# A change to a kernel

A Trainium2 kernel in raw Bass. Each change is traced through the code before it is run; then its result is given, and at the end why.

## The inputs

From the reference program:

~~~python
kernel_name = 'mk_gnn_ffn_d1_gnn_r8_e6b54f'
_drawn_inputs = setup_inputs
def setup_inputs(seed: int=0):
    np.random.seed(seed)
    _w = jnp.asarray
    def _rec_inputs():
        import jax
        import jax.numpy as jnp
        _gk = jax.random.key(seed)
        x = -0.0006008 + 1.001 * jax.random.normal(jax.random.fold_in(_gk, 1), (6250, 256), jnp.float32)
        src = jax.random.randint(jax.random.fold_in(_gk, 2), (100000,), 0, 6250, jnp.int32)
        dst = jax.random.randint(jax.random.fold_in(_gk, 3), (100000,), 0, 6250, jnp.int32)
        _o = jnp.argsort(dst, stable=True)
        src = src[_o]
        dst = dst[_o]
        return (x, src, dst)
    x, src, dst = _rec_inputs()
    def _L0_gnn_setup():
        import jax, jax.numpy as jnp
        import numpy as np
        N_NODES = 1250
        N_EDGES = 40000
        D_IN = 256
        D_OUT = 256
        key = jax.random.key(seed)
        k1, k2, k3, k4 = jax.random.split(key, 4)
        x = jax.random.normal(k1, (N_NODES, D_IN), dtype=jnp.float32)
        edge_index = jax.random.randint(k2, (2, N_EDGES), 0, N_NODES, dtype=jnp.int64)
        weight = jax.random.normal(k3, (2 * D_IN, D_OUT), dtype=jnp.float32) / np.sqrt(2 * D_IN)
        bias = jax.random.normal(k4, (D_OUT,), dtype=jnp.float32)
        return {'x': x, 'edge_index': edge_index, 'weight': weight, 'bias': bias}
    _L0_gnn_all = _L0_gnn_setup()
    _L0_gnn_in = {k: v for k, v in _L0_gnn_all.items() if k in ('weight', 'bias')}
    del _L0_gnn_all
    def _L0_ffn_setup():
        import math
        import jax, jax.numpy as jnp
        import numpy as np
        CAPACITY_FACTOR = 1.25
        key = jax.random.key(seed)
        ks = jax.random.split(key, 5)
        B, L, D, F, E = (8, 1024, 256, 1024, 8)
        h = jax.random.normal(ks[0], (B, L, D), dtype=jnp.float32)
        gate_w = jax.random.normal(ks[1], (D, E), dtype=jnp.float32) * 0.02
        gate_b = jnp.zeros((E,), dtype=jnp.float32)
        w1 = jax.random.normal(ks[2], (E, D, F), dtype=jnp.float32) * (1.0 / math.sqrt(D))
        b1 = jnp.zeros((E, F), dtype=jnp.float32)
        w2 = jax.random.normal(ks[3], (E, F, D), dtype=jnp.float32) * (1.0 / math.sqrt(F))
        b2 = jnp.zeros((E, D), dtype=jnp.float32)
        return {'h': h, 'gate_w': gate_w, 'gate_b': gate_b, 'w1': w1, 'b1': b1, 'w2': w2, 'b2': b2}
    _L0_ffn_all = _L0_ffn_setup()
    _L0_ffn_in = {k: v for k, v in _L0_ffn_all.items() if k in ('gate_w', 'gate_b', 'w1', 'b1', 'w2', 'b2')}
    del _L0_ffn_all
    return {'x': x, 'src': src, 'dst': dst, 'L0_gnn_weight': _L0_gnn_in['weight'], 'L0_gnn_bias': _L0_gnn_in['bias'], 'L0_ffn_gate_w': _L0_ffn_in['gate_w'], 'L0_ffn_gate_b': _L0_ffn_in['gate_b'], 'L0_ffn_w1': _L0_ffn_in['w1'], 'L0_ffn_b1': _L0_ffn_in['b1'], 'L0_ffn_w2': _L0_ffn_in['w2'], 'L0_ffn_b2': _L0_ffn_in['b2']}
def setup_inputs(seed=0):
    import zlib
    import numpy as np
    out = dict(_drawn_inputs(seed))
    spreads = {'L0_ffn_gate_b': (0.0, 0.1), 'L0_ffn_b1': (0.0, 0.8), 'L0_ffn_b2': (0.0, 0.8)}
    factors = {}
    for name, (base, spread) in spreads.items():
        noise = np.random.default_rng([zlib.crc32(name.encode()), seed]).standard_normal(out[name].shape)
        drawn = base * np.exp(spread * noise) if base else spread * noise
        out[name] = jnp.asarray(drawn.astype(out[name].dtype))
    for name, factor in factors.items():
        out[name] = (out[name] * factor).astype(out[name].dtype)
    return out
~~~

## The kernel

This version passes the check below. Parts that the changes do not touch are left out, as marked.

~~~python
import numpy as np
import concourse.bass as bass
from concourse import mybir
from contextlib import ExitStack
FP32 = mybir.dt.float32
BF16 = mybir.dt.bfloat16
I32 = mybir.dt.int32
I16 = mybir.dt.int16
ALU = mybir.AluOpType
ACT = mybir.ActivationFunctionType
AX = mybir.AxisListType.X
P = 128
N = 6250
D = 256
E_EDGES = 100000
NB = -(-N // P)
LAST = N - (NB - 1) * P
TQ = 4
QE = TQ * P
QH = 98
NQ = 2 * QH
QS = 4
FULLQ = E_EDGES // QE
TAIL = E_EDGES - FULLQ * QE
PAD_DST = 16383
NPART = 3
XG = 7
NG = NB // XG
EX = 8
F = 1024
JF = F // P
KD = D // P
CAP = -(-5 * N // (4 * EX))
CH = -(-CAP // P)
SLOTS = CH * P
ROW = 260
C_OFF, C_RSTD, C_GATE, C_NODE = D, D + 1, D + 2, D + 3
EPS = 1e-5
AW = D + 1
TRIPS = NQ // QS
C0 = EX
TABW = 2 * TRIPS + 6
NSLOTS = 2 * TRIPS + EX * CH + 6
RV = EX + 1
DISP_ROWS = EX * SLOTS + P
FAR = 1 << 20
def gnn_moe_layer(nc, x, src, dst, gnn_w, gnn_b, gate_w, gate_b, w1, b1, w2, b2, out):
    ds = bass.ds
    parts_d = nc.dram_tensor("parts_d", (N, NPART * D), BF16, kind="Internal").ap()
    disp_d = nc.dram_tensor("disp_d", (DISP_ROWS, ROW), FP32, kind="Internal").ap()
    ctx = ExitStack()
    with ctx:
        def sb(name, shape, dt):
            return ctx.enter_context(nc.sbuf_tensor(name, shape, dt))
        def pb(name, shape):
            return ctx.enter_context(nc.psum_tensor(name, shape, FP32))
        def sem(name):
            return ctx.enter_context(nc.semaphore(name))
        w1_sb = sb("w1_sb", [P, KD, EX * F], FP32)
        w2_sb = sb("w2_sb", [P, JF, EX * D], FP32)
        acc = sb("acc", [P, NB * AW], FP32)
# ... lines 62 to 68 left out
        tri = sb("tri", [P, P], BF16)
        ones = sb("ones", [P, P], BF16)
# ... lines 71 to 83 left out
        qtab = sb("qtab", [1, NQ + QS, 2], I16)
# ... lines 85 to 89 left out
        seen = sb("seen", [P, EX], FP32)
# ... lines 91 to 94 left out
        row = sb("row", [P, ROW], FP32)
        slot = sb("slot", [P, 1], I32)
        left_i = sb("left_i", [1, EX], I32)
        sm = sb("sm", [P, 32], FP32)
        g8 = sb("g8", [P, 8, EX], FP32)
        hot = sb("hot", [P, EX], BF16)
# ... lines 101 to 103 left out
        b2_b = sb("b2_b", [P, D], FP32)
# ... lines 105 to 110 left out
        def carve(flat, at, n):
            return flat[:, at:at + n]
        XW = XG * D
# ... lines 114 to 134 left out
        ps_b = pb("ps_b", [P, 512])
        ps_h = pb("ps_h", [P, F])
# ... lines 137 to 168 left out
        acc_done = sem("acc_done")
# ... lines 170 to 174 left out
        cat_ready = sem("cat_ready")
# ... lines 176 to 187 left out
        logit_ps = sem("logit_ps")
        logit_ready = sem("logit_ready")
        exp_ready = sem("exp_ready")
        hot_ready = sem("hot_ready")
        count_ps = sem("count_ps")
        row_ready = sem("row_ready")
        x1_out = sem("x1_out")
        disp_out = sem("disp_out")
# ... lines 196 to 198 left out
        ys_in = sem("ys_in")
        xc_ready = sem("xc_ready")
        xc_ps = sem("xc_ps")
        xct_ready = sem("xct_ready")
        hid_ps = sem("hid_ps")
        hid_ready = sem("hid_ready")
        hidt_ps = sem("hidt_ps")
        hidt_ready = sem("hidt_ready")
        y_ready = sem("y_ready")
        res_ready = sem("res_ready")
        res_out = sem("res_out")
        block = ctx.enter_context(nc.Block())
        def chunks(t):
            return t - (C0 - 1)
        @block.sync
        def _(sp):
            def load_x(g):
                blocks = XG if g < NG - 1 else XG - 1
                sp.dma_start(xin[g % 3][:, 0:blocks * D].rearrange("p (b d) -> p b d", d=D),
                             x[ds(g * (XG * P), blocks * P), :].rearrange("(b p) d -> p b d", p=P)
                             ).then_inc(xin_in[g % 3], 16)
                if g == NG - 1:
                    sp.dma_start(xin[g % 3][0:LAST, (XG - 1) * D:XG * D], x[(NB - 1) * P:N, :]
                                 ).then_inc(xin_in[g % 3], 16)
            def store_parts(g, s, blocks):
                sp.dma_start(parts_d[ds(g * (XG * P), blocks * P), :].rearrange("(b p) d -> p b d", p=P),
                             parts[s][:, 0:blocks * NPART * D].rearrange("p (b d) -> p b d", d=NPART * D)
                             ).then_inc(parts_out[s], 16)
# ... lines 227 to 260 left out
            def load_weights(e, half):
                if half == 0:
                    for k in range(KD):
                        sp.dma_start(w1_sb[:, k, ds(e * F, F)],
                                     w1[ds(e, 1), k * P:(k + 1) * P, :].rearrange("e p f -> p (e f)")
                                     ).then_inc(weights_in, 16)
                else:
                    for j in range(0, JF, 4):
                        sp.dma_start(w2_sb[:, j:j + 4, ds(e * D, D)],
                                     w2[ds(e, 1), j * P:(j + 4) * P, :].rearrange("e (j p) f -> p (e j) f", p=P)
                                     ).then_inc(weights_in, 16)
# ... lines 272 to 274 left out
            def next_block(t, known):
                if known is None:
                    sp.load([blk2], ntab[0:1, ds(t, 1)])
                    return sp.snap(sp.snap(blk2, min_val=0, max_val=NB - 2) * P)
                return known * P
            def load_node(t, known=None, rows=P):
                b = next_block(t, known)
                if not isinstance(t, int):
                    sp.wait_ge(xb_free, t)
                sp.dma_start(xb[0:rows, :], x[ds(b, rows), :]).then_inc(xb_in, 16)
            def load_xs(t):
                sp.sem_inc(sp_turn, 1)
                sp.load(code, ctab[0:1, ds(t, 1), :])
                sp.dma_start(xs[:, :], disp_d[ds(sp.snap(code[0], min_val=0, max_val=EX * SLOTS), P), :]
                             ).then_inc(xs_in, 16)
            def load_ys(t):
                sp.load(code, ctab[0:1, ds(t, 1), :])
                first = sp.snap(code[0], min_val=0, max_val=EX * SLOTS)
                e = sp.snap(code[1], min_val=0, max_val=EX - 1)
                if not isinstance(t, int):
                    sp.wait_ge(res_out, 16 * chunks(t))
                sp.dma_start(ys[:, :], disp_d[ds(first, P), :]).then_inc(ys_in, 16)
                sp.dma_start(b2_b[:, :], b2[ds(e, 1), :].to_broadcast((P, D))).then_inc(ys_in, 16)
            def trip(t, node=True, chunk=True, known=None, rows=P, next_known=None, next_rows=P, next_node=True,
                     weights=False):
                if weights:
                    load_weights(t, 0)
                if node:
                    if known is None:
                        sp.load([blk], ntab[0:1, ds(t, 1)])
                    b = sp.snap(sp.snap(blk, min_val=0, max_val=NB - 2) * P) if known is None else known * P
                    sp.wait_ge(x1_ready, t + 1)
                    sp.dma_start(out[ds(b, rows), :], row[0:rows, 0:D]).then_inc(x1_out, 16)
                    if next_node:
                        load_node(t + 1, next_known, next_rows)
                if weights:
                    load_weights(t, 1)
                if chunk:
                    sp.wait_ge(code_ready, chunks(t))
                    sp.wait_ge(xc_ready, chunks(t))
                    if node:
                        sp.sem_inc(sp_turn, 1)
                        sp.wait_ge(disp_out, 16 * t)
                        sp.wait_ge(x1_out, 16 * t)
                    load_xs(t + 1)
                    load_ys(t)
# ... lines 321 to 351 left out
        def _(pool):
# ... lines 353 to 387 left out
            AC = NB * AW // NG
# ... lines 389 to 402 left out
            def gather(t, k, half):
                free = pool.snap((t * QS + k) * TQ + 2 * half + 2)
                turn = pool.snap(t * QS + (k + 1))
                pool.wait_ge(idx_ready, turn)
                pool.wait_ge(ring_free, free)
                pool.sem_inc(pool_turn, 1)
                for j in (2 * half, 2 * half + 1):
                    pool.indirect_dma_start(
                        ring[:, (k % 2) * TQ + j, :], None, parts_d[:, :],
                        bass.IndirectOffsetOnAxis(ap=idx[:, k * TQ + j:k * TQ + j + 1], axis=0)
                    ).then_inc(gathered[(2 * k + half) % 4], 16)
            def dispatch(t, rows=P):
                pool.wait_ge(row_ready, t + 1)
                pool.sem_inc(pool_turn, 1)
                pool.indirect_dma_start(
                    disp_d[:, :], bass.IndirectOffsetOnAxis(ap=slot[0:rows, 0:1], axis=0), row[0:rows, :], None,
                    bounds_check=EX * SLOTS - 1, oob_is_err=False).then_inc(disp_out, 16)
            def results(t):
                pool.wait_ge(res_ready, chunks(t))
                pool.sem_inc(pool_turn, 1)
                pool.indirect_dma_start(
                    out[:, :], bass.IndirectOffsetOnAxis(ap=node_i[:, 0:1], axis=0), ys[:, 0:D], None,
                    bounds_check=N - 1, oob_is_err=False).then_inc(res_out, 16)
            def trip(t, quads=True, node=True, chunk=True):
                for k in range(QS):
                    for half in range(2):
                        if quads:
                            gather(t, k, half)
                    if k == 2 and node:
                        dispatch(t)
                    if k == 3 and chunk:
                        results(t)
# ... lines 435 to 456 left out
        def _(act):
            def rsqrt_start(to, of, tmp):
                act.activation(tmp, of, ACT.Ln)
                act.drain()
                return act.activation(to, tmp, ACT.Exp, scale=-0.5)
# ... lines 462 to 482 left out
            last, end, t_reg = (act.alloc_register(n) for n in ("last_node_slot", "chunk_end", "slot"))
            def prepare_node(t, known=None):
                if known is None:
                    act.load([blk], ntab[0:1, ds(t, 1)])
                    known = act.snap(blk, min_val=0, max_val=NB - 2)
                act.wait_ge(xb_in, 16 * (t + 1))
                act.wait_ge(deg_ready, t + 1)
                act.activation(cat[:, 0:D], xb[:, :], ACT.Identity, scale=rstd1[:, ds(known, 1)],
                               bias=off1[:, ds(known, 1)])
                act.activation(cat[:, D:2 * D], acc[:, ds(known * AW, D)], ACT.Identity, scale=sm[:, 21:22]
                               ).then_inc(cat_ready, 1)
            def prepare_chunk():
                act.activation(hid[:, 0:D], xs[:, 0:D], ACT.Identity, scale=xs[:, C_RSTD:C_RSTD + 1],
                               bias=xs[:, C_OFF:C_OFF + 1]).then_inc(xc_ready, 1)
            def trip(t, node=True, chunk=True, next_node=True, next_known=None):
                c = chunks(t)
                if node:
                    act.wait_ge(cat_ps, t + 1)
                    act.activation(cat_t[:, :, :], ps_a[:, :, :], ACT.Copy).then_inc(catt_ready, 1)
                if chunk:
                    act.wait_ge(xc_ps, c)
                    act.activation(xc_t, ps_t[:, 0:KD, :], ACT.Copy).then_inc(xct_ready, 1)
                    act.load(code, ctab[0:1, ds(t, 1), :])
                    e = act.snap(code[1], min_val=0, max_val=EX - 1)
                if node:
                    act.wait_ge(z_ready, t + 1)
                    act.activation(hid_t[:, KD:2 * KD, :], ps_a[:, 0:KD, :], ACT.Square,
                                   accum_out=sm[:, 0:1])
                    act.drain()
                    rsqrt_start(sm[:, 2:3], sm[:, 0:1], sm[:, 1:2]).then_inc(norm_ready, 1)
                if chunk:
                    for h in range(2):
                        act.wait_ge(hid_ps, 2 * c - 1 + h)
                        act.activation(hid[:, h * 512:(h + 1) * 512], ps_h[:, h * 512:(h + 1) * 512],
                                       ACT.Copy).then_inc(hid_ready, 1)
                if chunk:
                    for h in range(2):
                        act.wait_ge(hidt_ps, 2 * c - 1 + h)
                        for j in range(h * 4, h * 4 + 4):
                            done = act.activation(hid_t[:, j, :], ps_t[:, j, :], ACT.Relu,
                                                  bias=b1_t[:, ds(e * JF + j, 1)])
                        done.then_inc(hidt_ready, 1)
                if node:
                    act.wait_ge(var2_ready, t + 1)
                    rsqrt_start(sm[:, 12:13], sm[:, 10:11], sm[:, 11:12]).then_inc(ln2_ready, 1)
                if node:
                    act.wait_ge(stat2_ready, t + 1)
                    act.activation(cat[:, D:2 * D], row[:, 0:D], ACT.Identity, scale=row[:, C_RSTD:C_RSTD + 1],
                                   bias=row[:, C_OFF:C_OFF + 1]).then_inc(xl_ready, 1)
                if node:
                    act.wait_ge(xl_ps, t + 1)
                    act.activation(cat_t[:, 0:KD, :], ps_a[:, 0:KD, :], ACT.Copy).then_inc(xlt_ready, 1)
                    act.wait_ge(logit_ready, t + 2)
                    act.activation(g8[:, 1, :], g8[:, 0, :], ACT.Exp, bias=sm[:, 16:17],
                                   accum_out=sm[:, 17:18]).then_inc(exp_ready, 1)
                    if next_node:
                        prepare_node(t + 1, next_known)
                if chunk:
                    act.wait_ge(xs_in, 16 * (c + 1))
                    prepare_chunk()
            prepare_node(0)
            with act.Fori(0, C0) as t:
                trip(t, chunk=False)
            act.wait_ge(xs_in, 16)
            prepare_chunk()
            with act.Fori(C0, TRIPS) as t:
                trip(t)
            act.load([last], ends[0:1, 0:1])
            act.reg_mov(t_reg, TRIPS)
            with act.While(lambda: act.snap(t_reg) + 1 < act.snap(last)):
                trip(act.snap(t_reg, min_val=0, max_val=TABW - 2))
                act.reg_add(t_reg, t_reg, 1)
            trip(act.snap(t_reg, min_val=0, max_val=TABW - 2), next_known=NB - 1)
            act.reg_add(t_reg, t_reg, 1)
            trip(act.snap(t_reg, min_val=0, max_val=TABW - 1), next_node=False)
            act.reg_add(t_reg, t_reg, 1)
            act.wait_ge(ends_ready, 1)
            act.load([end], ends[0:1, 1:2])
            with act.While(lambda: act.snap(t_reg) < act.snap(end)):
                trip(act.snap(t_reg, min_val=0, max_val=NSLOTS - 1), node=False)
                act.reg_add(t_reg, t_reg, 1)
        @block.tensor
        def _(pe):
# ... lines 566 to 614 left out
            def quad(t, k, between):
                pe.reg_mov(b, regs[2 * k])
                with pe.While(lambda: pe.snap(b) < pe.snap(regs[2 * k + 1])):
                    pe.wait_ge(sel_ready, pe.snap(n) + 1)
                    pe.wait_ge(acc_done, pe.snap(n) + 2)
                    visit(t, k, (k + 1) % 2, False)
                    pe.reg_add(n, n, 1)
                    pe.reg_add(b, b, 1)
                pe.wait_ge(sel_ready, pe.snap(n) + 1)
                pe.wait_ge(acc_done, pe.snap(n) + 1)
                visit(t, k, k % 2, True, between)
                pe.reg_add(n, n, 1)
            def trip(t, quads=True, node=True, chunk=True, alone=False):
                c = chunks(t)
                if chunk and not alone:
                    pe.load(code, ctab[0:1, ds(t, 1), :])
                    e = pe.snap(code[1], min_val=0, max_val=EX - 1)
                def cat_transposes():
                    pe.wait_ge(cat_ready, t + 1)
                    pe.wait_ge(logit_ready, t + 1)
                    for k in range(2 * KD):
                        last_ = pe.transpose(ps_a[:, k, :], cat[:, k * P:(k + 1) * P], ident[:, :])
                    last_.then_inc(cat_ps, 1)
                def xc_transposes():
                    pe.wait_ge(xc_ready, c)
                    for k in range(KD):
                        last_ = pe.transpose(ps_t[:, k, :], hid[:, k * P:(k + 1) * P], ident[:, :])
                    last_.then_inc(xc_ps, 1)
                def linear(h):
                    if h == 0:
                        pe.wait_ge(catt_ready, t + 1)
                    for k in (2 * h, 2 * h + 1):
                        last_ = pe.matmul(ps_a[:, 0:KD, :], cat_t[:, k, :], gw_sb[:, k, :],
                                          start=(k == 0), stop=(k == 2 * KD - 1))
                    if h == 1:
                        last_.then_inc(z_ready, 1)
                def up(h):
                    if h == 0:
                        if node:
                            pe.wait_ge(row_ready, t + 1)
                        pe.wait_ge(xct_ready, c)
                    for k in range(KD):
                        last_ = pe.matmul(ps_h[:, h * 512:(h + 1) * 512], xc_t[:, k, :],
                                          w1_sb[:, k, ds(e * F + h * 512, 512)],
                                          start=(k == 0), stop=(k == KD - 1))
                    last_.then_inc(hid_ps, 1)
                def hid_transposes(h):
                    pe.wait_ge(hid_ready, 2 * c - 1 + h)
                    for j in range(h * 4, h * 4 + 4):
                        last_ = pe.transpose(ps_t[:, j, :], hid[:, j * P:(j + 1) * P], ident[:, :])
                    last_.then_inc(hidt_ps, 1)
                def down(js):
                    for j in js:
                        if j == 0:
                            pe.wait_ge(res_ready, c)
                        if j % 4 == 0:
                            pe.wait_ge(hidt_ready, 2 * c - 1 + j // 4)
                        last_ = pe.matmul(ps_b[:, 0:D], hid_t[:, j, :], w2_sb[:, j, ds(e * D, D)],
                                          start=(j == 0), stop=(j == JF - 1))
                    if js[-1] == JF - 1:
                        last_.then_inc(y_ready, 1)
                def xl_transposes():
                    pe.wait_ge(xl_ready, t + 1)
                    for k in range(KD):
                        last_ = pe.transpose(ps_a[:, k, :], cat[:, D + k * P:D + (k + 1) * P], ident[:, :])
                    last_.then_inc(xl_ps, 1)
                def gate():
                    pe.wait_ge(xlt_ready, t + 1)
                    for k in range(KD):
                        last_ = pe.matmul(ps_a[:, 3, 0:EX], cat_t[:, k, :], gatew_sb[:, k, :],
                                          start=(k == 0), stop=(k == KD - 1))
                    last_.then_inc(logit_ps, 1)
                def counts(rows=P):
                    pe.wait_ge(hot_ready, t + 1)
                    pe.matmul(ps_h[:, 0:EX], tri[0:rows, :], hot[0:rows, :], start=True, stop=True)
                    pe.matmul(ps_h[:, EX:2 * EX], ones[0:rows, :], hot[0:rows, :],
                              start=True, stop=True).then_inc(count_ps, 1)
                if alone:
                    return counts(LAST)
                def steps(*parts_):
                    def run():
                        for on, f, *args in parts_:
                            if on:
                                f(*args)
                    return run
                plan = [[steps(), steps((node, cat_transposes), (chunk, xc_transposes)), steps((node, counts)),
                         steps((node, linear, 0), (node, linear, 1))],
                        [steps((chunk, up, 0)), steps((chunk, up, 1)), steps(), steps()],
                        [steps((chunk, hid_transposes, 0)), steps((chunk, hid_transposes, 1)), steps(),
                         steps((chunk, down, (0, 1)))],
                        [steps((chunk, down, (2, 3))), steps((chunk, down, (4, 5))), steps((chunk, down, (6, 7))),
                         steps((node, xl_transposes), (node, gate))]]
                for k in range(QS):
                    if quads:
                        quad(t, k, plan[k])
                    else:
                        for step in plan[k]:
                            step()
                if quads:
                    pe.load(regs, qtab[0:1, ds(t * QS + QS, QS), :])
            pe.load(regs, qtab[0:1, 0:QS, :])
            with pe.Fori(0, C0) as t:
                trip(t, chunk=False)
            pe.wait_ge(weights_in, 16 * EX * (KD + JF // 4))
            with pe.Fori(C0, TRIPS) as t:
                trip(t)
            pe.load([last], ends[0:1, 0:1])
            pe.reg_mov(t_reg, TRIPS)
            with pe.While(lambda: pe.snap(t_reg) < pe.snap(last)):
                trip(pe.snap(t_reg, min_val=0, max_val=TABW - 1), quads=False)
                pe.reg_add(t_reg, t_reg, 1)
            trip(pe.snap(t_reg, min_val=0, max_val=TABW - 1), quads=False)
            pe.reg_add(t_reg, t_reg, 1)
            trip(pe.snap(t_reg), alone=True)
            pe.wait_ge(ends_ready, 1)
            pe.load([end], ends[0:1, 1:2])
            with pe.While(lambda: pe.snap(t_reg) < pe.snap(end)):
                trip(pe.snap(t_reg, min_val=0, max_val=NSLOTS - 1), quads=False, node=False)
                pe.reg_add(t_reg, t_reg, 1)
        @block.vector
        def _(dve):
            def newton(to, v, r, tmp):
                dve.tensor_tensor(tmp, v, r, ALU.mult)
                dve.drain()
                dve.tensor_tensor(tmp, tmp, r, ALU.mult)
                dve.drain()
                dve.tensor_scalar(tmp, tmp, -0.5, 1.5, ALU.mult, ALU.add)
                dve.drain()
                return dve.tensor_tensor(to, tmp, r, ALU.mult)
            def half_newton(v, r, to):
                dve.scalar_tensor_tensor(out=to, in0=v, scalar=r, in1=r, op0=ALU.mult, op1=ALU.mult)
                dve.drain()
                return dve.tensor_scalar(to, to, -0.5, 1.5, ALU.mult, ALU.add)
            dve.sem_inc(acc_done, 1)
            def edge_lists():
# ... lines 750 to 776 left out
                dve.tensor_copy(qtab[0:1, 0:NQ, :].rearrange("o q m -> o m q"),
                                ps_b[0:1, 0:4 * QH].rearrange("o (m q) -> o m q", m=2)).then_inc(qtab_ready, 1)
            def slot_tables():
                count, ta, tb, tc = tabs
# ... lines 781 to 806 left out
                dve.memset(other[:, 0:1], 0.0)
                dve.tensor_tensor(other[:, 1:TABW], cur[:, 0:TABW - 1], count[:, 0:TABW - 1], ALU.add)
                dve.drain()
                dve.tensor_copy(ntab[:, :], other[:, 0:TABW])
                dve.tensor_scalar(last_f[:, :], other[:, TRIPS + 1:TRIPS + 2], -1.0, float(TRIPS + NB), ALU.mult, ALU.add)
                dve.tensor_tensor(tc[:, 0:TABW - 1], other[:, 1:TABW], other[:, 0:TABW - 1], ALU.subtract)
                dve.memset(tc[:, TABW - 1:TABW], 0.0)
                dve.drain().then_inc(vrow, 1)
                dve.tensor_copy(ends[:, 0:1], last_f[:, :]).then_inc(qtab_ready, 1)
                dve.wait_ge(valid_ps, 1)
                dve.tensor_copy(valid[:, :], ps_b[:, 0:TABW])
                dve.drain().then_inc(valid_ready, 1)
                dve.memset(ps_b[:, 0:D], 0.0)
                dve.memset(ps_h[:, 0:2 * EX], 0.0)
            def stats(g):
                s = g % 2
                dve.wait_ge(xin_in[g % 3], 16 * (g // 3 + (1 if g < NG - 1 else 2)))
                x_g = xin[g % 3][:, :].rearrange("p (b d) -> p b d", d=D)
                o = s * 2 * XG
                for b in range(XG):
                    dve.bn_stats(bn1[:, b * 6:(b + 1) * 6], x_g[:, b, :])
                dve.drain()
                for b in range(XG):
                    dve.bn_aggr(mv1[:, o + 2 * b:o + 2 * b + 2], bn1[:, b * 6:(b + 1) * 6])
                dve.drain()
                dve.tensor_scalar(mv1[:, o + 1:o + 2 * XG:2], mv1[:, o + 1:o + 2 * XG:2], EPS, None,
                                  ALU.add).then_inc(var1_ready, 1)
            stats(0)
            for g in range(NG):
# ... lines 836 to 864 left out
            def quad_rows(q, k):
                dve.tensor_copy(dst_q[:, k, :], dst_t[:, ds(q, 1), :])
                dve.tensor_copy(idx[:, k * TQ:(k + 1) * TQ], src_t[:, ds(q, 1), :]).then_inc(idx_ready, 1)
            def select(k, s, b):
                dve.scalar_tensor_tensor(
                    out=sel[:, s, :, :], in0=lane[:, :].rearrange("p (j m) -> p j m", j=1).to_broadcast((P, TQ, P)),
                    scalar=block0[:, ds(b, 1)],
                    in1=dst_q[:, k, :].rearrange("p (j m) -> p j m", m=1).to_broadcast((P, TQ, P)),
                    op0=ALU.add, op1=ALU.is_equal).then_inc(sel_ready, 1)
            def add(s, b):
                to = acc[:, ds(b * AW, AW)]
                dve.tensor_tensor(to, to, ps_q[s][:, 0:AW], ALU.add).then_inc(acc_done, 1)
            n = dve.alloc_register("visits")
            b = dve.alloc_register("visit_block")
            pending = dve.alloc_register("pending_block")
            regs = [dve.alloc_register(f"quad_blocks{i}") for i in range(2 * QS)]
            dve.reg_mov(n, 0)
            dve.reg_mov(pending, 0)
            for q in range(3):
                quad_rows(q, q)
            dve.drain()
            blk = dve.alloc_register("node_block")
            last, end, t_reg = (dve.alloc_register(m) for m in ("last_node_slot", "chunk_end", "slot"))
            def select_quad(k):
                dve.reg_mov(b, regs[2 * k])
                with dve.While(lambda: dve.snap(b) < dve.snap(regs[2 * k + 1])):
                    to = dve.snap(b, min_val=0, max_val=NB - 1)
                    dve.drain()
                    dve.wait_ge(visit_done, dve.snap(n) + 2)
                    select(k, (k + 1) % 2, to)
                    add((k + 1) % 2, dve.snap(pending, min_val=0, max_val=NB - 1))
                    dve.reg_mov(pending, b)
                    dve.reg_add(n, n, 1)
                    dve.reg_add(b, b, 1)
                to = dve.snap(b, min_val=0, max_val=NB - 1)
                dve.drain()
                dve.wait_ge(visit_done, dve.snap(n) + 1)
                select(k, k % 2, to)
            def add_last(t, k):
                dve.wait_ge(visit_done, dve.snap(n) + 2)
                add((k + 1) % 2, dve.snap(pending, min_val=0, max_val=NB - 1))
                dve.reg_mov(pending, b)
                dve.reg_add(n, n, 1)
                quad_rows(t * QS + k + 3, (k + 3) % QS)
            def block_of(t, known):
                if known is None:
                    dve.load([blk], ntab[0:1, ds(t, 1)])
                    return dve.snap(blk, min_val=0, max_val=NB - 2)
                return known
            def prepare_node(t, known=None):
                c = block_of(t, known)
                dve.tensor_copy(sm[:, 26:27], node_id[:, ds(c, 1)])
                dve.tensor_scalar(sm[:, 21:22], acc[:, ds(c * AW + D, 1)], 1.0, None, ALU.max)
                dve.drain()
                dve.reciprocal(sm[:, 21:22], sm[:, 21:22]).then_inc(deg_ready, 1)
            def chains(*steps):
                steps = [list(c) for c in steps if c]
                for r in range(max(len(c) for c in steps)):
                    if r:
                        dve.drain()
                    for c in steps:
                        if r < len(c):
                            c[r]()
            def finish_row(t):
                def s0():
                    dve.wait_ge(count_ps, t + 1)
                    dve.tensor_tensor(g8[:, 6, :], ps_h[:, 0:EX], seen[:, :], ALU.add)
                    dve.tensor_scalar(sm[:, 24:25], sm[:, 19:20], float(-SLOTS), float((EX + RV) * SLOTS - 1),
                                      ALU.mult, ALU.add)
                def s1():
                    dve.tensor_tensor(g8[:, 6, :], g8[:, 6, :], hot[:, :], ALU.mult)
                    dve.tensor_tensor(seen[:, :], ps_h[:, EX:2 * EX], seen[:, :], ALU.add)
                def s2():
                    dve.tensor_reduce(sm[:, 22:23], g8[:, 6, :], AX, ALU.max)
                def s3():
                    dve.tensor_scalar(sm[:, 23:24], sm[:, 22:23], float(CAP), float(EX * SLOTS), ALU.is_gt, ALU.mult)
                    dve.tensor_tensor(sm[:, 24:25], sm[:, 22:23], sm[:, 24:25], ALU.add)
                def s4():
                    dve.tensor_tensor(slot[:, :], sm[:, 23:24], sm[:, 24:25], ALU.add).then_inc(row_ready, 1)
                return [s0, s1, s2, s3, s4]
            def new_row(t):
                dve.wait_ge(norm_ready, t + 1)
                half_newton(sm[:, 0:1], sm[:, 2:3], sm[:, 3:4])
                dve.drain()
                dve.tensor_tensor(sm[:, 4:5], sm[:, 3:4], sm[:, 2:3], ALU.mult)
                dve.drain()
                dve.wait_ge(x1_out, 16 * (t + 1))
                dve.wait_ge(disp_out, 16 * (t + 1))
                dve.scalar_tensor_tensor(out=row[:, 0:D], in0=ps_a[:, 0:KD, :].rearrange("p k d -> p (k d)"), scalar=sm[:, 4:5], in1=xb[:, :],
                                         op0=ALU.mult, op1=ALU.add)
                dve.drain().then_inc(xb_free, 1)
                dve.tensor_tensor(row[:, 0:D], row[:, 0:D], gb_sb[:, :], ALU.add).then_inc(x1_ready, 1)
                dve.drain()
                dve.bn_stats(bn[:, :], row[:, 0:D])
                dve.drain()
                dve.bn_aggr(sm[:, 8:10], bn[:, :])
                dve.drain()
                dve.tensor_scalar(sm[:, 10:11], sm[:, 9:10], EPS, None, ALU.add).then_inc(var2_ready, 1)
                dve.tensor_copy(row[:, C_NODE:C_NODE + 1], sm[:, 26:27])
            def normalise_row(t):
                dve.wait_ge(ln2_ready, t + 1)
                half_newton(sm[:, 10:11], sm[:, 12:13], sm[:, 13:14])
                dve.tensor_scalar(sm[:, 14:15], sm[:, 8:9], sm[:, 12:13], -1.0, ALU.mult, ALU.mult)
                dve.drain()
                dve.tensor_tensor(row[:, C_RSTD:C_RSTD + 1], sm[:, 13:14], sm[:, 12:13], ALU.mult)
                dve.tensor_tensor(row[:, C_OFF:C_OFF + 1], sm[:, 13:14], sm[:, 14:15], ALU.mult)
                dve.drain().then_inc(stat2_ready, 1)
            def route(t):
                def s0():
                    dve.wait_ge(logit_ps, t + 1)
                    dve.tensor_tensor(g8[:, 0, :], ps_a[:, 3, 0:EX], gateb_sb[:, :], ALU.add)
                def s1():
                    dve.tensor_reduce(sm[:, 16:17], g8[:, 0, :], AX, ALU.max, negate=True).then_inc(logit_ready, 1)
                def s2():
                    dve.wait_ge(exp_ready, t + 1)
                    dve.reciprocal(sm[:, 18:19], sm[:, 17:18])
                def s3():
                    dve.tensor_scalar(g8[:, 2, :], g8[:, 1, :], sm[:, 18:19], None, ALU.mult)
                def s4():
                    dve.tensor_reduce(row[:, C_GATE:C_GATE + 1], g8[:, 2, :], AX, ALU.max)
                def s5():
                    dve.scalar_tensor_tensor(out=g8[:, 3, :], in0=g8[:, 2, :], scalar=row[:, C_GATE:C_GATE + 1],
                                             in1=rev9[:, :], op0=ALU.is_equal, op1=ALU.mult)
                def s6():
                    dve.tensor_reduce(sm[:, 25:26], g8[:, 3, :], AX, ALU.max)
                def s7():
                    dve.tensor_scalar(sm[:, 19:20], sm[:, 25:26], valid[:, ds(t, 1)], None, ALU.mult)
                def s8():
                    dve.tensor_scalar(hot[:, :], rev9[:, :], sm[:, 19:20], None, ALU.is_equal).then_inc(hot_ready, 1)
                return [s0, s1, s2, s3, s4, s5, s6, s7, s8]
            def choose(t, whole=True):
                lim, least = (float((CAP // P) * P), float(P)) if whole else (float(CAP), 1.0)
                have, cand, hit, take = (g8[0:1, r, :] for r in (4, 5, 4, 7))
                def s0():
                    dve.scalar_tensor_tensor(out=have, in0=seen[0:1, :], scalar=lim, in1=taken[:, :],
                                             op0=ALU.min, op1=ALU.subtract)
                def s1():
                    dve.scalar_tensor_tensor(out=cand, in0=have, scalar=least, in1=rev[0:1, :],
                                             op0=ALU.is_ge, op1=ALU.mult)
                def s2():
                    dve.tensor_reduce(sm[0:1, 27:28], cand, AX, ALU.max)
                def s3():
                    dve.tensor_scalar(hit, rev[0:1, :], sm[0:1, 27:28], None, ALU.is_equal)
                    dve.tensor_scalar(sm[0:1, 28:29], sm[0:1, 27:28], 1.0, -1.0, ALU.max, ALU.mult)
                def s4():
                    dve.tensor_tensor(take, hit, taken[:, :], ALU.mult)
                    dve.tensor_scalar(ctab[0:1, ds(t + 2, 1), 1], sm[0:1, 28:29], float(EX), None, ALU.add)
                def s5():
                    dve.tensor_reduce(sm[0:1, 29:30], take, AX, ALU.max)
                    dve.scalar_tensor_tensor(out=taken[:, :], in0=hit, scalar=float(P), in1=taken[:, :],
                                             op0=ALU.mult, op1=ALU.add)
                def s6():
                    dve.scalar_tensor_tensor(out=sm[0:1, 30:31], in0=sm[0:1, 27:28], scalar=float(-SLOTS),
                                             in1=sm[0:1, 29:30], op0=ALU.mult, op1=ALU.add)
                def s7():
                    dve.tensor_scalar(ctab[0:1, ds(t + 2, 1), 0], sm[0:1, 30:31], float(EX * SLOTS), None, ALU.add)
                def s8():
                    dve.sem_inc(code_ready, 1)
                return [s0, s1, s2, s3, s4, s5, s6, s7, s8]
            def result(t, node):
                c = chunks(t)
                y, keep, lim = b2_b, cat[:, 0:D], cat[:, D:2 * D]
                def s0():
                    if node:
                        dve.wait_ge(cat_ps, t + 1)
                    dve.wait_ge(y_ready, c)
                    dve.wait_ge(ys_in, 32 * c)
                    dve.tensor_tensor(y[:, :], ps_b[:, 0:D], b2_b[:, :], ALU.add)
                def s1():
                    dve.tensor_scalar(y[:, :], y[:, :], ys[:, C_GATE:C_GATE + 1], None, ALU.mult)
                def s2():
                    dve.tensor_scalar(lim, y[:, :], -1e4, 1e4, ALU.max, ALU.min)
                    dve.tensor_tensor(keep, y[:, :], y[:, :], ALU.is_equal)
                def s3():
                    dve.tensor_tensor(lim, lim, keep, ALU.mult)
                def s4():
                    dve.tensor_scalar(keep.bitcast(I32), y[:, :], 0.0, 0.0, ALU.mult, ALU.is_equal)
                def s5():
                    dve.copy_predicated(lim, keep.bitcast(I32), y[:, :])
                    dve.tensor_copy(node_i[:, :], ys[:, C_NODE:C_NODE + 1])
                def s6():
                    dve.tensor_tensor(ys[:, 0:D], lim, ys[:, 0:D], ALU.add)
                def s7():
                    dve.sem_inc(res_ready, 1)
                return [s0, s1, s2, s3, s4, s5, s6, s7]
            def trip(t, quads=True, node=True, chunk=True, known=None, next_node=True, next_known=None):
                if quads:
                    dve.wait_ge(cat_ready, t + 1)
                    add_last(t, 0)
                    select_quad(1)
                chains(finish_row(t) if node else [], result(t, node) if chunk else [])
                if quads:
                    add_last(t, 1)
                    select_quad(2)
                if quads:
                    add_last(t, 2)
                    select_quad(3)
                if node:
                    new_row(t)
                    normalise_row(t)
                if quads:
                    add_last(t, 3)
                    dve.load(regs, qtab[0:1, ds(t * QS + QS, QS), :])
                    select_quad(0)
                if node and next_node:
                    prepare_node(t + 1, next_known)
                chains(route(t) if node else [], choose(t, whole=node) if chunk and next_node else [])
            dve.sem_inc(hot_ready, 1)
            dve.sem_inc(logit_ready, 1)
            dve.sem_inc(code_ready, 1)
            dve.wait_ge(const_in, 16 * 4)
            prepare_node(0)
            dve.wait_ge(cat_ready, 1)
            dve.load(regs, qtab[0:1, 0:QS, :])
            select_quad(0)
            with dve.Fori(0, C0) as t:
                trip(t, chunk=False)
            with dve.Fori(C0, TRIPS) as t:
                trip(t)
            dve.drain()
            dve.wait_ge(visit_done, dve.snap(n) + 2)
            add((NQ - 1) % 2, dve.snap(pending, min_val=0, max_val=NB - 1))
            dve.drain()
            dve.load([last], ends[0:1, 0:1])
            dve.reg_mov(t_reg, TRIPS)
            with dve.While(lambda: dve.snap(t_reg) + 1 < dve.snap(last)):
                trip(dve.snap(t_reg, min_val=TRIPS, max_val=TABW - 4), quads=False)
                dve.reg_add(t_reg, t_reg, 1)
            trip(dve.snap(t_reg, min_val=TRIPS, max_val=TABW - 4), quads=False, next_known=NB - 1)
            dve.reg_add(t_reg, t_reg, 1)
            trip(dve.snap(t_reg, min_val=TRIPS, max_val=TABW - 3), quads=False, known=NB - 1, next_node=False)
            dve.reg_add(t_reg, t_reg, 1)
            chains(finish_row(dve.snap(t_reg)))
            dve.drain()
            dve.tensor_scalar(g8[0:1, 4, :], seen[0:1, :], float(CAP), float(P - 1), ALU.min, ALU.add)
# ... lines 1100 to 1122 left out
_INS = ["x", "src", "dst", "L0_gnn_weight", "L0_gnn_bias", "L0_ffn_gate_w", "L0_ffn_gate_b",
        "L0_ffn_w1", "L0_ffn_b1", "L0_ffn_w2", "L0_ffn_b2"]
def kernel(**inputs):
# ... lines 1126 to 1129 left out
    for name in _INS:
        a = np.ascontiguousarray(inputs[name])
        arrays[f"in_{name}"] = a
        args.append(nc.dram_tensor(f"in_{name}", a.shape, mybir.dt.from_np(a.dtype), kind="ExternalInput").ap())
    args.append(nc.dram_tensor("out_0", (N, D), FP32, kind="ExternalOutput").ap())
# ... lines 1135 to 1138 left out
~~~

## The check

Each version is built for the chip and then run in the instruction-level simulator with its race detector on. The run must end, and the outputs must be finite and agree with the reference within bounds. A version can fail by a data race, a semaphore race, a deadlock, NaN or inf, wrong values, a read of memory that it has not written, or a refusal by the build. The simulator fills memory that was never written with NaN and refuses most reads of bytes that still belong to an earlier tile.

## Change 1, to the kernel above

~~~diff
--- before.py
+++ after.py
@@ -205,6 +205,7 @@
         hidt_ps = sem("hidt_ps")
         hidt_ready = sem("hidt_ready")
         y_ready = sem("y_ready")
+        y_read = sem("y_read")
         res_ready = sem("res_ready")
         res_out = sem("res_out")
         block = ctx.enter_context(nc.Block())
@@ -532,14 +533,15 @@
                 if node:
                     act.wait_ge(xl_ps, t + 1)
                     act.activation(cat_t[:, 0:KD, :], ps_a[:, 0:KD, :], ACT.Copy).then_inc(xlt_ready, 1)
-                    act.wait_ge(logit_ready, t + 2)
-                    act.activation(g8[:, 1, :], g8[:, 0, :], ACT.Exp, bias=sm[:, 16:17],
-                                   accum_out=sm[:, 17:18]).then_inc(exp_ready, 1)
                     if next_node:
                         prepare_node(t + 1, next_known)
                 if chunk:
                     act.wait_ge(xs_in, 16 * (c + 1))
                     prepare_chunk()
+                if node:
+                    act.wait_ge(logit_ready, t + 2)
+                    act.activation(g8[:, 1, :], g8[:, 0, :], ACT.Exp, bias=sm[:, 16:17],
+                                   accum_out=sm[:, 17:18]).then_inc(exp_ready, 1)
             prepare_node(0)
             with act.Fori(0, C0) as t:
                 trip(t, chunk=False)
@@ -650,8 +652,6 @@
                         last_.then_inc(z_ready, 1)
                 def up(h):
                     if h == 0:
-                        if node:
-                            pe.wait_ge(row_ready, t + 1)
                         pe.wait_ge(xct_ready, c)
                     for k in range(KD):
                         last_ = pe.matmul(ps_h[:, h * 512:(h + 1) * 512], xc_t[:, k, :],
@@ -666,7 +666,9 @@
                 def down(js):
                     for j in js:
                         if j == 0:
-                            pe.wait_ge(res_ready, c)
+                            pe.wait_ge(y_read, c)
+                            if node:
+                                pe.wait_ge(row_ready, t + 1)
                         if j % 4 == 0:
                             pe.wait_ge(hidt_ready, 2 * c - 1 + j // 4)
                         last_ = pe.matmul(ps_b[:, 0:D], hid_t[:, j, :], w2_sb[:, j, ds(e * D, D)],
@@ -686,8 +688,10 @@
                     last_.then_inc(logit_ps, 1)
                 def counts(rows=P):
                     pe.wait_ge(hot_ready, t + 1)
-                    pe.matmul(ps_h[:, 0:EX], tri[0:rows, :], hot[0:rows, :], start=True, stop=True)
-                    pe.matmul(ps_h[:, EX:2 * EX], ones[0:rows, :], hot[0:rows, :],
+                    if chunk:
+                        pe.wait_ge(y_read, c)
+                    pe.matmul(ps_b[:, D:D + EX], tri[0:rows, :], hot[0:rows, :], start=True, stop=True)
+                    pe.matmul(ps_b[:, D + EX:D + 2 * EX], ones[0:rows, :], hot[0:rows, :],
                               start=True, stop=True).then_inc(count_ps, 1)
                 if alone:
                     return counts(LAST)
@@ -697,9 +701,9 @@
                             if on:
                                 f(*args)
                     return run
-                plan = [[steps(), steps((node, cat_transposes), (chunk, xc_transposes)), steps((node, counts)),
+                plan = [[steps(), steps((node, cat_transposes), (chunk, xc_transposes)), steps(),
                          steps((node, linear, 0), (node, linear, 1))],
-                        [steps((chunk, up, 0)), steps((chunk, up, 1)), steps(), steps()],
+                        [steps((node, counts), (chunk, up, 0)), steps((chunk, up, 1)), steps(), steps()],
                         [steps((chunk, hid_transposes, 0)), steps((chunk, hid_transposes, 1)), steps(),
                          steps((chunk, down, (0, 1)))],
                         [steps((chunk, down, (2, 3))), steps((chunk, down, (4, 5))), steps((chunk, down, (6, 7))),
@@ -817,7 +821,6 @@
                 dve.tensor_copy(valid[:, :], ps_b[:, 0:TABW])
                 dve.drain().then_inc(valid_ready, 1)
                 dve.memset(ps_b[:, 0:D], 0.0)
-                dve.memset(ps_h[:, 0:2 * EX], 0.0)
             def stats(g):
                 s = g % 2
                 dve.wait_ge(xin_in[g % 3], 16 * (g // 3 + (1 if g < NG - 1 else 2)))
@@ -925,15 +928,17 @@
                     for c in steps:
                         if r < len(c):
                             c[r]()
+            def nothing():
+                pass
             def finish_row(t):
                 def s0():
                     dve.wait_ge(count_ps, t + 1)
-                    dve.tensor_tensor(g8[:, 6, :], ps_h[:, 0:EX], seen[:, :], ALU.add)
+                    dve.tensor_tensor(g8[:, 6, :], ps_b[:, D:D + EX], seen[:, :], ALU.add)
                     dve.tensor_scalar(sm[:, 24:25], sm[:, 19:20], float(-SLOTS), float((EX + RV) * SLOTS - 1),
                                       ALU.mult, ALU.add)
                 def s1():
                     dve.tensor_tensor(g8[:, 6, :], g8[:, 6, :], hot[:, :], ALU.mult)
-                    dve.tensor_tensor(seen[:, :], ps_h[:, EX:2 * EX], seen[:, :], ALU.add)
+                    dve.tensor_tensor(seen[:, :], ps_b[:, D + EX:D + 2 * EX], seen[:, :], ALU.add)
                 def s2():
                     dve.tensor_reduce(sm[:, 22:23], g8[:, 6, :], AX, ALU.max)
                 def s3():
@@ -952,6 +957,7 @@
                 dve.wait_ge(disp_out, 16 * (t + 1))
                 dve.scalar_tensor_tensor(out=row[:, 0:D], in0=ps_a[:, 0:KD, :].rearrange("p k d -> p (k d)"), scalar=sm[:, 4:5], in1=xb[:, :],
                                          op0=ALU.mult, op1=ALU.add)
+                dve.tensor_copy(row[:, C_NODE:C_NODE + 1], sm[:, 26:27])
                 dve.drain().then_inc(xb_free, 1)
                 dve.tensor_tensor(row[:, 0:D], row[:, 0:D], gb_sb[:, :], ALU.add).then_inc(x1_ready, 1)
                 dve.drain()
@@ -960,7 +966,6 @@
                 dve.bn_aggr(sm[:, 8:10], bn[:, :])
                 dve.drain()
                 dve.tensor_scalar(sm[:, 10:11], sm[:, 9:10], EPS, None, ALU.add).then_inc(var2_ready, 1)
-                dve.tensor_copy(row[:, C_NODE:C_NODE + 1], sm[:, 26:27])
             def normalise_row(t):
                 dve.wait_ge(ln2_ready, t + 1)
                 half_newton(sm[:, 10:11], sm[:, 12:13], sm[:, 13:14])
@@ -1029,7 +1034,7 @@
                         dve.wait_ge(cat_ps, t + 1)
                     dve.wait_ge(y_ready, c)
                     dve.wait_ge(ys_in, 32 * c)
-                    dve.tensor_tensor(y[:, :], ps_b[:, 0:D], b2_b[:, :], ALU.add)
+                    dve.tensor_tensor(y[:, :], ps_b[:, 0:D], b2_b[:, :], ALU.add).then_inc(y_read, 1)
                 def s1():
                     dve.tensor_scalar(y[:, :], y[:, :], ys[:, C_GATE:C_GATE + 1], None, ALU.mult)
                 def s2():
@@ -1052,22 +1057,22 @@
                     dve.wait_ge(cat_ready, t + 1)
                     add_last(t, 0)
                     select_quad(1)
-                chains(finish_row(t) if node else [], result(t, node) if chunk else [])
+                chains(result(t, node) if chunk else [], ([nothing] if chunk else []) + finish_row(t) if node else [])
                 if quads:
                     add_last(t, 1)
                     select_quad(2)
                 if quads:
                     add_last(t, 2)
                     select_quad(3)
+                    dve.load(regs, qtab[0:1, ds(t * QS + QS, QS), :])
                 if node:
                     new_row(t)
+                    if next_node:
+                        prepare_node(t + 1, next_known)
                     normalise_row(t)
                 if quads:
                     add_last(t, 3)
-                    dve.load(regs, qtab[0:1, ds(t * QS + QS, QS), :])
                     select_quad(0)
-                if node and next_node:
-                    prepare_node(t + 1, next_known)
                 chains(route(t) if node else [], choose(t, whole=node) if chunk and next_node else [])
             dve.sem_inc(hot_ready, 1)
             dve.sem_inc(logit_ready, 1)
~~~

### Trace

1. Hunks in diff order.
- New semaphore `y_read`.
- ACT `trip`: the `Exp` on `g8[:, 1, :]` and its `logit_ready` wait move behind `prepare_node(t + 1)` and `prepare_chunk`.
- PE `up`: the `row_ready` wait goes.
- PE `down`: waits `y_read >= c` in place of `res_ready`, plus `row_ready` in node trips.
- PE `counts`: output moves from `ps_h[:, 0:16]` to `ps_b[:, 256:272]`; adds `y_read >= c` under `if chunk`.
- PE plan: `counts` moves from quad 0 to quad 1, before `up(0)`.
- DVE: the `ps_h` memset goes.
- DVE `finish_row`: reads `ps_b[:, D:...]`; `nothing` added.
- DVE `new_row`: the `C_NODE` copy moves earlier.
- DVE `result` s0: increments `y_read`.
- DVE `trip`: chain order swapped, `load(regs)` and `prepare_node(t + 1)` moved earlier.

2. Constants: NB = 49, NQ = 196, QS = 4, so TRIPS = 49. C0 = 8 and `chunks(t)` = t - 7. `result` runs in every trip from 8 on, so after DVE trip t `y_read` stands at t - 7 = `chunks(t)`. No other increment of `y_read` is added.

3. The skew of chunks. The passing code's `down` in trip t waits `res_ready, c`, which `result(t)` gives. So `result(t)` consumes the y of the chunk before, with a starting `y_ready` that must come from lines left out. With the change, `down` at t = 8 waits `y_read >= 1`, given by s0 of `result(8)`. The read of `ps_b[:, 0:D]` is then complete before `down` overwrites it. That order holds.

4. Does `counts` in a normal trip wait on something behind it? At t = 8, it sits in PE quad 1, first step, and waits `hot_ready >= 9` (one seed plus routes 0 to 7) and `y_read >= 1`. DVE reaches `result(8)` after `add_last(8, 0)` and `select_quad(1)`. Those need visits up to quad 0's last and quad 1's earlier ones; the `between` steps ride on a quad's last visit. s0 needs `cat_ps >= 9`, from quad 0. `add_last(8, 1)` comes after the chains. No cycle; the same holds at a middle trip, t = 30 with c = 23.

5. Chain order. With both parts on, the second list is `[nothing] + finish_row(t)`. Round 0 issues `result` s0, which raises `y_read`; round 1 issues `finish_row` s0, which waits `count_ps, t + 1`. Had both stood in round 0 with `finish_row` first, DVE would block before raising `y_read`. The conditional parses as `(... + finish_row(t)) if node else []`, as needed.

6. PSUM bank of `ps_b`: 512 fp32 is one 2 KiB bank, and columns 256 to 271 fit. The Trainium skill's PSUM page says a first matmul clears the written-bits of the whole bank in the quadrants it writes. `counts` runs in quad 1 and `down` accumulates in quads 2 and 3, so no count falls inside an open group. The second count matmul does not need the bits of the first. DVE reads of the counts precede `row_ready`, which `down` now waits for; the y read precedes `y_read`, which `counts` waits for. No collision between PE writes and DVE reads in a normal trip.

7. The removed memset of `ps_h[:, 0:2 * EX]`: printed readers of those columns are ACT's hid copies, after `up` writes with `start=True`. The new count columns are written with `start=True` before `count_ps`, so they need no memset either.

8. ACT order. In trip t, `prepare_node(t + 1)` needs `deg_ready >= t + 2`, which DVE now gives before `normalise_row(t)`. `prepare_chunk` needs `xs_in >= 16 * (c + 1)`; SP issues that after `x1_ready`, `code_ready`, `xc_ready` at `chunks(t)`, `disp_out` and `x1_out` at 16t. None of these comes from `route(t)`, which now stalls on the later `Exp`. No cycle there.

9. Moved rows. `C_NODE` is copied from `sm[:, 26:27]` after the `x1_out` and `disp_out` waits and is followed by a drain before `prepare_node` rewrites column 26. Column 21 is rewritten after ACT used it for node t: `cat_ready` or, without quads, `cat_ps` via `result` shows that. `load(regs)` follows `select_quad(3)`, whose bounds have been used, and `add_last(t, 3)` uses none of `regs`.

10. `prepare_node(t + 1)` now reads `acc` before `add_last(t, 3)` adds the pending visit of quad 3. Whether a block can need that visit depends on `ntab`, built in `slot_tables`, which is partly left out. This stays a possible wrong value, not a settled one.

11. The tail. Write L for `last`. PE runs trips up to L - 1 in its While, then `trip(L, quads=False)`, then increments `t_reg` and calls `trip(pe.snap(t_reg), alone=True)` with t = L + 1. Defaults there are `node=True, chunk=True`. `alone` skips only the `code` load; `return counts(LAST)` enters `counts` with `chunk` true. Does the new wait apply? `if chunk: pe.wait_ge(y_read, c)` has c = L + 1 - 7 = L - 6.

12. Who can raise `y_read` to L - 6? DVE's While ends with t = L - 1; it runs trip L - 1 and then trip L with `next_node=False`. `result(L)` leaves `y_read` at L - 7. DVE then increments `t_reg` to L + 1 and issues `chains(finish_row(dve.snap(t_reg)))`. Its s0 is `dve.wait_ge(count_ps, t + 1)`, that is L + 2.

13. `count_ps` gets one increment per `counts`. Trips 0 to L give L + 1, and the missing one is the lone `counts` of step 11. PE waits for `y_read >= L - 6`, whose next increment could come only from a later `result` on DVE, which is in order and stuck behind `count_ps >= L + 2`. With L = 60: PE waits for 54, `y_read` is 53; DVE waits for `count_ps` 62, its value is 61. Lines left out after `finish_row` cannot help, since DVE does not reach them. Before the change, the lone `counts` waited only `hot_ready >= L + 2`, which `route(L)` and the seed give.

14. Weighing. The cycle between PE's lone `counts` and DVE's last `finish_row` holds on every schedule and for every L. The early read of `acc` in step 10 could harm values, but no run reaches output comparison. No data race was found ahead of the tail. The forecast is a hang after the last node trip, on `y_read` and `count_ps`.

Verdict before the run: it deadlocks (chance of passing: 3 in 100).

### Result

The version failed with a data race.

~~~text
RaceCondition: Single-core race (core 0)
READ(acc) without proper synchronization with prior op WRITE(acc) which is DVE instruction #304, but this READ is only synchronized with DVE instructions through #303.
Prior Instruction I-3761 : DVE TensorTensor out=[dt.float32@acc_set:R[DVE_tmp_3766][[12593, 128], [1, 257]]] in=[dt.float32@acc_set:R[DVE_tmp_3766][[12593, 128], [1, 257]], dt.float32@ps_q0_set:[[512, 128], [1, 257]]] op=AluOpType.add  update:S[acc_done]++1
Current Instruction I-1131 : ACT Activation out=[dt.float32@cat_set+256:[[512, 128], [1, 256]]] in=[dt.float32@acc_set:R[Activation_tmp_1129][[12593, 128], [1, 256]], 0, dt.float32@sm_set+21:[[32, 128], [1, 1]], 0] func=ActivationFunctionType.Identity  update:S[cat_ready]++1
~~~

## Trying a fix

The message pairs DVE's add of `ps_q0` into `acc` (#304) with ACT's `acc` read in `prepare_node`. `add_last(t, 3)` adds with `s = (3 + 1) % 2 = 0`. It directly follows `normalise_row`, whose last drain raises `stat2_ready` and likely covers DVE instructions through #303. The change raises `deg_ready` before that add and before the adds in `select_quad(0)`, so ACT may read a block still being summed; step 10 feared only a missing sum. The next `cat_ready` wait comes too late. `deg_ready` must follow these adds: only the DVE `prepare_node` goes back, since a wait cannot supply the missing sum. Steps 11 to 13 also hold: the lone `counts` waits for a `y_read` that only a later `result` gives. That wait must not apply there; `hot_ready` already follows `result(L)`.

~~~diff
--- before.py
+++ after.py
@@ -689,5 +689,5 @@
                 def counts(rows=P):
                     pe.wait_ge(hot_ready, t + 1)
-                    if chunk:
+                    if chunk and not alone:
                         pe.wait_ge(y_read, c)
                     pe.matmul(ps_b[:, D:D + EX], tri[0:rows, :], hot[0:rows, :], start=True, stop=True)
@@ -1068,10 +1068,10 @@
                 if node:
                     new_row(t)
-                    if next_node:
-                        prepare_node(t + 1, next_known)
                     normalise_row(t)
                 if quads:
                     add_last(t, 3)
                     select_quad(0)
+                if node and next_node:
+                    prepare_node(t + 1, next_known)
                 chains(route(t) if node else [], choose(t, whole=node) if chunk and next_node else [])
             dve.sem_inc(hot_ready, 1)
~~~

`deg_ready` again follows every add of the trip, and the next add waits for `cat_ready`, so the read of `acc` is enclosed. ACT's `Exp` stays behind `prepare_node`, whose DVE half precedes `route`: no cycle. The lone `counts` follows the earlier y read through `hot_ready`, and the next `result` follows `count_ps`; it clears the bank's bits, but the pending y keeps its data. Left-out users of `ps_b` or `ps_h` remain the main risk. Chance of passing: 82 in 100.

The patched version passed the check.

The run confirms that the two hunks together remove the race and that the tail ends; neither was run alone, nor on a chip. The patch cures, giving up the early `prepare_node`. "`deg_ready` must follow these adds" is too strong for the race: adds in `select_quad(0)` could wait for `cat_ready`, and "the missing sum" guesses at `ntab`. "the next add waits for `cat_ready`" fails after the loop; `exp_ready` orders that `add`.

## Why change 1 failed

A read needs synchronisation with each conflicting write; the Trainium skill's architecture page says engines synchronise only through semaphores. Before, `deg_ready` and `logit_ready, t + 2` followed the adds; with the change, no wait ahead of ACT's read followed `add_last(t, 3)`. Chip harm is unclear: whether the block read can need that visit rests on `ntab`, partly left out.

For the tail, a wait must not need an increment behind the waiter's own result: `counts` raises `count_ps` only after `y_read`.

The trace in hindsight. Step 10 stood at the right place, `prepare_node(t + 1)` before `add_last(t, 3)`, but treated it as a possible wrong value resting on `ntab`. It did not ask what orders ACT's read of `acc` against that `add`, and left out the adds in `select_quad(0)`. It also called the added visit one "of quad 3"; where quad 3 has a single visit, it is quad 2's last, since the adds lag by one visit.

Step 8 found the moved `logit_ready` wait cycle-free without seeing that it also ordered the read. Step 14's "No data race was found ahead of the tail" therefore misled: its ranking put a tail hang above a fault inside the quad trips.

The hang of steps 11 to 13 recounts correctly, but was never run, as the race stopped the run first. The patched version removes it with `if chunk and not alone`.

To carry over. When a semaphore-raising step is moved ahead of writes to a buffer that another engine reads, or a wait is moved behind that read, list the writes now left after the increments that the read still waits for, and find what orders each with the read. Do this before ranking faults at the tail.
